# A change to a kernel

A Trainium2 kernel in raw Bass. Each change is traced through the code before it is run; then its result is given, and at the end why.

## The inputs

From the reference program:

~~~python
kernel_name = 'mk_seq_postln_d1_jaxref_r4_19c1e3'
~~~

The reference program's inputs, by name, type and shape:

~~~text
L0_attn_x: float32 [4, 1024, 512]
L0_attn_w_qkv: float32 [512, 6144]
L0_attn_w_o: float32 [2048, 512]
L0_ffn_router_w: float32 [32, 512]
L0_ffn_e_bias: float32 [32]
L0_ffn_W_gate: float32 [32, 512, 256]
L0_ffn_W_up: float32 [32, 512, 256]
L0_ffn_W_down: float32 [32, 256, 512]
L0_ffn_shared_gate: float32 [512, 512]
L0_ffn_shared_up: float32 [512, 512]
L0_ffn_shared_down: float32 [512, 512]
~~~

## The kernel

This version passes the check below. Parts that the changes do not touch are left out, as marked.

~~~python
from contextlib import ExitStack
import concourse.bass as bass
from concourse import mybir
F32 = mybir.dt.float32
F32R = mybir.dt.float32r
U32 = mybir.dt.uint32
BF16 = mybir.dt.bfloat16
ALU = mybir.AluOpType
ACT = mybir.ActivationFunctionType
AX_X = mybir.AxisListType.X
P = 128
NB = 512
HI, LO = 0, 1
# ... lines 14 to 17 left out
    def wait_ge(self, sem, value):
        if not (isinstance(value, int) and value <= 0):
            self.eng.wait_ge(sem, value)
class Chain:
    def __init__(self, eng, sem):
        self.eng, self.sem, self.n = eng, sem, 0
    def then(self, ins):
        ins.then_inc(self.sem, 1)
        self.n += 1
# ... lines 27 to 31 left out
    def step(self, ins):
        self.then(ins)
        self.settle()
RSQRT_SEED = 0x5F3759DF
NEWTON = 3
def ln_rsqrt(dve, link, eps, var, v, g, a, times=1.0):
# ... lines 38 to 41 left out
        link.step(dve.scalar_tensor_tensor(out=a, in0=g, scalar=-0.5, in1=g, op0=ALU.mult, op1=ALU.mult))
        link.step(dve.tensor_tensor(a, a, v, ALU.mult))
        link.step(dve.scalar_tensor_tensor(out=g, in0=a, scalar=1.5, in1=g, op0=ALU.add, op1=ALU.mult))
KEPT = []
class Norm1:
    def __init__(self, nc, ctx, D):
        self.stack = ExitStack()
        KEPT.append(self)
class Handover:
    def __init__(self, nc, ctx, E, D, I, C_SLOTS):
        self.c_slots = C_SLOTS
# ... lines 53 to 59 stand in the diff
    calls = KEPT.pop()
    with calls.stack as ctx:
# ... lines 62 to 68 stand in the diff
    H = w_o.shape[0] // DH
    M = B * H
    C = D // P
    T = S // P
    HALVES = S // NB
    PAIRS = M // 2
    PB = H // 2
    SCALE = float(DH) ** -0.5
    Q, K, V = range(3)
    G = 3 * HALVES
    assert T == 8 and HALVES == 2 and PB == T and C == 4
    N = B * S
    E = router_wT.shape[1]
    I = shared_w[0].shape[1]
    IE = weights[0].shape[2]
    KC, IC, EC = D // P, I // P, IE // P
    TT = NB // P
# ... lines 86 to 97 stand in the diff
    LATE = (1, 3, 5)
    PARTS_OF = {0: 0, 2: 1, 4: 0, 6: 1, 7: 0, 1: 0, 3: 1, 5: 0}
    ROWS_OF = {0: (2, 0), 1: (0, 0), 2: (1, 0), 3: (0, 1), 4: (2, 1), 5: (0, 2)}
    TURN_ORDER = tuple((c, False) for c in range(TURNS)) + tuple((c, True) for c in LATE)
# ... lines 102 to 105 left out
    def sb(name, shape, dt=F32, of=ctx):
        return of.enter_context(nc.sbuf_tensor(name, shape, dt))
    def sem(name):
        return ctx.enter_context(nc.semaphore(name))
    def rounded(tile):
        return tile.bitcast(F32)
    def as_rows(tile):
        return tile.rearrange("p (j d) -> p j d", j=TT)
    xt = sb("xt", [P, 2, 2, C, S], F32R)
# ... lines 115 to 121 stand in the diff
    before = sb("before", [P, P], BF16)
    every = sb("every", [P, P], BF16)
    iota_e = sb("iota_e", [P, E])
# ... lines 125 to 132 stand in the diff
    small = sb("small", [P, 3, TT])
# ... lines 134 to 144 stand in the diff
        cs = sb("cs", [P, 2, S], F32R, of=own_ctx)
        w_sb = sb("w_sb", [P, 2, 3, C, DH], F32R, of=own_ctx)
        wo_raw = sb("wo_raw", [P, 2, D], of=own_ctx)
        wo_sb = sb("wo_sb", [P, 2, 2, D], F32R, of=own_ctx)
        v_sb = sb("v_sb", [P, 2, S], of=own_ctx)
        val2 = sb("val2", [P, 2, 2, S], F32R, of=own_ctx)
        ones = sb("ones", [P, P], F32R, of=own_ctx)
# ... lines 152 to 161 left out
    parts = xt[:, 1].rearrange("p a c s -> p (a c s)").rearrange("p (q a k t) -> p q a k t", q=2, a=2, k=KC)
    wd_sb = parts[:, 1].rearrange("p a k t -> p (a k t)")\
        .rearrange("p (q a k d) -> p q a k d", q=2, a=2, k=EC)
    hb = qk[:, 0].rearrange("p r a s -> p (r a s)").rearrange("p (a k t) -> p a k t", a=2, k=IC)
    s_down = qk[:, 1].rearrange("p r a s -> p (r a s)").rearrange("p (a k i) -> p a k i", a=2, k=KC)
    sg = raws[:, 0:2 * NB].rearrange("p (f t) -> p f t", f=2)
# ... lines 168 to 179 stand in the diff
    o_shift = sb("o_shift", [P, TURNS, TT])
    o_mv = sb("o_mv", [P, TURNS, TT, 2])
# ... lines 182 to 192 stand in the diff
    pair_hi = sb("pair_hi", [P, TT * NG, 2])
    pair_lo = sb("pair_lo", [P, TT * NG, 2])
# ... lines 195 to 199 left out
    gi = sb("gi", [P, TT, 8], U32)
    g_hot = sb("g_hot", [P, TT, TKG, NG])
    g_mask = sb("g_mask", [P, TT, NG])
    masked = sb("masked", [P, TT, E])
# ... lines 204 to 219 stand in the diff
    p_o = psum[:, 6:8]
# ... lines 221 to 226 stand in the diff
    in_w = [sem(f"in_w{r}") for r in range(3)]
# ... lines 228 to 234 left out
    act_w, act_wo, act_x = sem("act_w"), sem("act_wo"), sem("act_x")
# ... lines 236 to 248 stand in the diff
    act_q, dve_st, act_ln = sem("act_q"), sem("dve_st"), sem("act_ln")
    pe_t, act_t, dve_t = sem("pe_t"), sem("act_t"), sem("dve_t")
    pe_r, dve_l, act_r = sem("pe_r"), sem("dve_l"), sem("act_r")
    dve_w, pe_c, dve_e = sem("dve_w"), sem("pe_c"), sem("dve_e")
# ... lines 253 to 256 left out
    in_ex = [[sem(f"in_ex{q}{h}") for h in range(2)] for q in range(2)]
    dve_who = sem("dve_who")
# ... lines 259 to 261 left out
    act_eh, dve_eh, pe_ey, act_ey = sem("act_eh"), sem("dve_eh"), sem("pe_ey"), sem("act_ey")
    in_late = [sem(f"in_late{q}") for q in range(2)]
    in_o = [sem(f"in_o{q}") for q in range(len(out_rows))]
    out_o = [sem(f"out_o{q}") for q in range(len(out_rows))]
    dve_o, act_o = sem("dve_o"), sem("act_o")
    def xt_part(par, part, c, at, size):
        whole = xt[:].rearrange("p a h c t -> p (a h c t)")
        return whole[:, bass.ds(par * (2 * C * S) + at + (part * C * S + c * S), size)]
    w_dram = w_qkv.rearrange("(c p) (r h f) -> p r h c f", p=P, r=3, f=DH)
    wo_dram = w_o.rearrange("(h p) d -> p h d", p=P)
# ... lines 272 to 277 stand in the diff
    def rows_of(dram, c):
        return dram.rearrange("(c j p) d -> c p j d", p=P, j=TT)[c]
# ... lines 280 to 283 left out
    def share(c):
# ... lines 285 to 292 stand in the diff
            [rows_c[:].rearrange("p j d -> p (j d)"), y_sb[:, 0:TT].rearrange("p j d -> p (j d)")][q - 2]
        return flat.rearrange("p (r k i) -> p r k i", r=2, k=KC)
    def down_of(e):
        q = e % RING
        flat = raw_own[:, q, GU:] if q < 2 else \
            [xT_flat[:, 0:EC * D], y_sb[:, TT:TT + EC].rearrange("p j d -> p (j d)")][q - 2]
# ... lines 299 to 327 left out
    def _(sp):
# ... lines 329 to 373 left out
        def load_rows(c):
            q, k = ROWS_OF[c]
            sp.dma_start(rows_buf[q], rows_of(x2, c)).then_inc(in_rows[q], 16)
        def store_x(c):
            on_sp.wait_ge(act_ln, TT * (c + 1))
            sp.dma_start(rows_of(x2, c), shared_rows(c)).then_inc(out_x[c - 6], 16)
        def store_a(c):
            on_sp.wait_ge(dve_a, TT * (share(c) + 1))
            sp.dma_start(rows_of(acc, c), shared_rows(c)).then_inc(out_a[c if c >= 6 else ROWS_OF[c][0]], 16)
# ... lines 383 to 392 left out
        def load_late(c):
# ... lines 394 to 401 left out
            sp.dma_start(x2_late[i % 2], rows_of(x2, c)).then_inc(in_late[i % 2], 16)
        def load_o(c):
            q = OUT_BUF[c]
            on_sp.wait_ge(out_o[q], 16 * OUT_USE[c])
            sp.dma_start(out_rows[q], rows_of(acc, c)).then_inc(in_o[q], 16)
        def store_o(c, tiles=range(TT)):
# ... lines 408 to 410 left out
            at = slice(tiles[0], tiles[-1] + 1)
            sp.dma_start(rows_of(out_v, c)[:, at], out_rows[q][:, at]).then_inc(out_o[q], 16)
# ... lines 413 to 416 left out
        load_w(1, 1)
# ... lines 418 to 425 stand in the diff
            with sp.Fori(2, PB - 1) as k:
# ... lines 427 to 439 left out
        sp.dma_start(r_raw[:], router_wT.rearrange("(k p) e -> p k e", p=P)).then_inc(in_r, 16)
        for h in range(2):
            two = slice(2 * h, 2 * h + 2)
            sp.dma_start(s_raw[:, two], shared_w[2].rearrange("(k p) i -> p k i", p=P)[:, two]).then_inc(in_d[h], 16)
# ... lines 444 to 458 left out
        sp.wait_ge(out_a[2], 32)
# ... lines 460 to 470 stand in the diff
        for e in range(RING - 1, E):
            load_expert(e)
        load_late(1)
        load_late(3)
# ... lines 475 to 480 stand in the diff
        load_late(5)
# ... lines 482 to 494 left out
    def _(pool):
        on_pool = Since(pool)
        def lo_w(m, r):
            on_pool.wait_ge(act_w, 3 * m + r + 1)
            pool.tensor_tensor(w_sb[:, LO, r], w_raw[:, r], rounded(w_sb[:, HI, r]), ALU.subtract)\
                .then_inc(pool_w, 1)
        def lo_wo(m, r):
            on_pool.wait_ge(act_wo, m + 1)
            pool.tensor_tensor(wo_sb[:, r, LO], wo_raw[:, r], rounded(wo_sb[:, r, HI]), ALU.subtract)\
                .then_inc(pool_wo, 1)
        def lo_x(k):
            on_pool.wait_ge(act_x, k + 1)
            par, at = x_piece(k)
            for c in range(C):
                ins = pool.tensor_tensor(xt_part(par, LO, c, at, P), x_raw[:, c],
                                         rounded(xt_part(par, HI, c, at, P)), ALU.subtract)
            ins.then_inc(pool_x, 1)
        def pair(i):
            for s in range(2):
# ... lines 514 to 524 left out
                if not is_last(i):
# ... lines 526 to 546 stand in the diff
                           pattern=[[-1, P]], channel_multiplier=1).then_inc(pool_c, 1)
        pool.affine_select(out=before[:], in_=every[:], compare_op=ALU.is_gt, fill=0.0, base=0,
                           pattern=[[1, P]], channel_multiplier=-1).then_inc(pool_c, 1)
# ... lines 550 to 557 stand in the diff
                lo_w(m, r)
# ... lines 559 to 561 left out
        for h in range(2):
            two = slice(2 * h, 2 * h + 2)
# ... lines 564 to 581 stand in the diff
        for q, times in ((1, 1), (2, 2), (6, 1), (7, 1)):
            pool.wait_ge(out_a[q], 16 * times)
        for e in range(E):
            if e + 4 < E:
                gather(e + 4)
            add(e)
    @block.scalar
    def _(act):
        on_act = Since(act)
# ... lines 591 to 602 left out
        def write_x(c, tiles=range(TT)):
            on_act.wait_ge(dve_st, c + 1)
            for j in tiles:
                at = (c % 2) * TT + j
                act.activation(y_sb[:, at], y_sb[:, at], ACT.Identity, bias=n_shift[:, c % 2, j:j + 1],
                               scale=n_scale[:, c % 2, j:j + 1]).then_inc(act_ln, 1)
        def hi_t(c, j, late=False):
            t = t_index(c, late)
            on_act.wait_ge(pe_t, TT * t + j + 1)
            if split(c, late):
# ... lines 613 to 617 left out
                elif j == 0:
                    on_act.wait_ge(pe_f, IC * {7: 3, 1: 5}.get(c, n - 1))
                to = parts[:, PARTS_OF[c], HI, :, cols(j)]
            else:
                if j == 0:
                    on_act.wait_ge(pe_o, T * PAIRS)
                    on_act.wait_ge(pe_r, c - 1)
# ... lines 625 to 631 stand in the diff
            else:
                on_act.wait_ge(pe_r, c + 1)
                act.activation(prob[:], p_r[:, :, 0], ACT.Sigmoid).then_inc(act_r, 1)
        def sigmoid(n, f):
            on_act.wait_ge(pe_f, IC * n + f + 1)
            if n == 0 and f == 0:
                on_act.wait_ge(pool_w, 3 * M)
            on_act.wait_ge(dve_f1, IC * n + f - 1)
            act.activation(sg[:, f % 2], p_f(f % 2, 0), ACT.Sigmoid).then_inc(act_f, 1)
        def hi_hidden(n, f):
            on_act.wait_ge(dve_f, IC * n + f + 1)
# ... lines 643 to 646 left out
            act.copy(hb[:, HI, f], hf[:, f % 2]).then_inc(act_h, 1)
# ... lines 648 to 650 left out
        def hi_down(e):
            on_act.wait_ge(in_ew[e % RING][2], 16 * (e // RING + 1))
            on_act.wait_ge(pe_ey, 2 * (e - 1))
            act.copy(wd_sb[:, e % 2, HI], down_of(e)).then_inc(act_wd, 1)
        def copy_x(e):
            for b in range(2):
                on_act.wait_ge(pe_et, 2 * e + b + 1)
# ... lines 658 to 663 stand in the diff
            act.activation(esg[:, e % 2], expert_hidden(e, 0), ACT.Sigmoid).then_inc(act_ef, 1)
        def hi_h(e):
            on_act.wait_ge(dve_ef, e + 1)
            on_act.wait_ge(pe_ey, 2 * (e - 1))
            act.copy(ehb[:, e % 2, HI], ehf[:, e % 2]).then_inc(act_eh, 1)
        def weigh_e(e, h):
# ... lines 670 to 676 stand in the diff
            on_act.wait_ge(dve_o, i + 1 + (c == 5 and tiles[0] == 2))
            for j in tiles:
                act.activation(out_rows[q][:, j], out_rows[q][:, j], ACT.Identity,
                               bias=o_shift[:, i, j:j + 1], scale=o_scale[:, i, j:j + 1]).then_inc(act_o, 1)
        def hi_w(m, r):
            on_act.wait_ge(in_w[r], 16 * (m + 1))
            on_act.wait_ge(pe_g, G * (m - 1) + 2 * r + 2)
            act.copy(w_sb[:, HI, r], w_raw[:, r]).then_inc(act_w, 1)
        def hi_wo(m, r, i):
            on_act.wait_ge(in_wo[r], 16 * i)
            on_act.wait_ge(pe_o, T * (i - 1))
            act.copy(wo_sb[:, r, HI], wo_raw[:, r]).then_inc(act_wo, 1)
        def hi_x(k, heads):
            on_act.wait_ge(in_x, 16 * (k - T + 1))
            on_act.wait_ge(pe_g, G * heads)
            par, at = x_piece(k)
            for c in range(C):
                ins = act.copy(xt_part(par, HI, c, at, P), x_raw[:, c])
            ins.then_inc(act_x, 1)
        def hi_g(m, par, g):
# ... lines 697 to 699 left out
            if r == V:
                if g == 4:
                    on_act.wait_ge(dve_v, 2 * (m - 1))
                act.copy(v_sb[:, par, at], p_g[:, g % 2]).then_inc(act_g, 1)
            else:
                if g == 0:
                    on_act.wait_ge(pe_s, T * (m - 1))
                act.activation(qk[:, par, r, HI, at], p_g[:, g % 2], ACT.Copy,
                               scale=SCALE if r == Q else 1.0).then_inc(act_g, 1)
        def hi_cs(m):
            on_act.wait_ge(dve_p, T * (m + 1))
            on_act.wait_ge(pe_cs, 2 * m)
            act.copy(cs[:, HI], colsum[:]).then_inc(act_cs, 1)
        def hi_val(m, r, i):
            on_act.wait_ge(dve_v, 2 * (m + 1))
            on_act.wait_ge(pe_o, T * (i - 1))
            act.copy(val2[:, r, HI], val[:, r]).then_inc(act_val, 1)
# ... lines 717 to 827 left out
        for f in range(IC):
            hidden(4, f)
        on_act.wait_ge(pe_f, IC * 4)
# ... lines 831 to 837 stand in the diff
        for e in range(E):
# ... lines 839 to 883 left out
    def _(dve):
        on_dve = Since(dve)
        tt, ts, stt = dve.tensor_tensor, dve.tensor_scalar, dve.scalar_tensor_tensor
        ro = Chain(dve, ro_c)
# ... lines 888 to 904 left out
        def scale_o(first, turns=1, tiles=range(TT)):
# ... lines 906 to 909 left out
            stt(out=o_shift[:, i, at], in0=o_mv[:, i, at, 0], scalar=-1.0, in1=o_scale[:, i, at],
                op0=ALU.mult, op1=ALU.mult).then_inc(dve_o, turns)
        def lo_t(c, j, late=False):
# ... lines 913 to 915 left out
            tt(two[:, LO], tile_t(t, j), rounded(two[:, HI]), ALU.subtract).then_inc(dve_t, 1)
        def add_logits(c):
            on_dve.wait_ge(pe_r, c + 1)
            on_dve.wait_ge(act_r, c)
            dve.tensor_reduce(logit[:], p_r.rearrange("p t a e -> p t e a"), AX_X, ALU.add).then_inc(dve_l, 1)
# ... lines 921 to 938 left out
        def choose_experts(c):
# ... lines 940 to 942 left out
            ro.then(tt(masked[:].rearrange("p t (g i) -> p (t g) i", i=GE),
                       sc[:].rearrange("p t (g i) -> p (t g) i", i=GE),
                       g_mask[:].rearrange("p t g -> p (t g)").unsqueeze(2).to_broadcast([P, TT * NG, GE]),
                       ALU.mult))
            ro.settle_idle(spare[:])
            for j in range(TT):
                ro.then(dve.max(e8[:, j], masked[:, j]))
            ro.settle_idle(spare[:])
            for j in range(TT):
# ... lines 952 to 988 stand in the diff
            if n == 0 and f == 0:
                on_dve.wait_ge(pool_x, T * (B + 1))
            tt(hf[:, f % 2], sg[:, f % 2], p_f(f % 2, 0), ALU.mult).then_inc(dve_f1, 1)
            on_dve.wait_ge(dve_f1, IC * n + f + 1)
            tt(hf[:, f % 2], hf[:, f % 2], p_f(f % 2, 1), ALU.mult).then_inc(dve_f, 1)
        def lo_hidden(n, f):
            on_dve.wait_ge(act_h, IC * n + f + 1)
            tt(hb[:, LO, f], hf[:, f % 2], rounded(hb[:, HI, f]), ALU.subtract).then_inc(dve_h, 1)
        def add_shared(u, j):
# ... lines 998 to 1002 left out
            else:
                rows = shared_rows(u)
                if u >= 6:
                    on_dve.wait_ge(out_x[u - 6], 16)
            tt(rows[:, j], rows[:, j], p_f(j // 2, j % 2), ALU.add).then_inc(dve_a, 1)
        def lo_down(e):
            on_dve.wait_ge(act_wd, e + 1)
            tt(wd_sb[:, e % 2, LO], down_of(e), rounded(wd_sb[:, e % 2, HI]), ALU.subtract).then_inc(dve_wd, 1)
        def times_e(e):
            on_dve.wait_ge(act_ef, e + 1)
            on_dve.wait_ge(act_eh, e - 1)
            tt(ehf[:, e % 2], esg[:, e % 2], expert_hidden(e, 0), ALU.mult).then_inc(dve_ef1, 1)
            on_dve.wait_ge(dve_ef1, e + 1)
            on_dve.wait_ge(pe_ef, 2 * (e + 1))
            tt(ehf[:, e % 2], ehf[:, e % 2], expert_hidden(e, 1), ALU.mult).then_inc(dve_ef, 1)
        def lo_h(e):
            on_dve.wait_ge(act_eh, e + 1)
            tt(ehb[:, e % 2, LO], ehf[:, e % 2], rounded(ehb[:, e % 2, HI]), ALU.subtract).then_inc(dve_eh, 1)
# ... lines 1021 to 1128 left out
        lo_hidden(0, 2)
        for j in range(6, 8):
            add_y(PAIRS, j)
        dve.wait_ge(act_s, 1)
# ... lines 1133 to 1139 stand in the diff
        lo_t(2, 1)
        choose_groups(0)
# ... lines 1142 to 1153 left out
        weigh(1)
        for n, u in enumerate(EARLY[1:3], 1):
# ... lines 1156 to 1161 stand in the diff
            times(n, 1)
# ... lines 1163 to 1168 stand in the diff
            lo_t(u + 2, 1)
            choose_groups(u + 1)
            times(n, 3)
            choose_experts(u + 1)
            lo_hidden(n, 3)
            lo_t(u + 2, 2)
            lo_t(u + 2, 3)
# ... lines 1176 to 1181 stand in the diff
        choose_groups(6)
        times(3, 0)
# ... lines 1184 to 1186 left out
        lo_hidden(3, 0)
        choose_experts(6)
        times(3, 1)
        lo_t(7, 2)
        lo_t(7, 3)
# ... lines 1192 to 1197 stand in the diff
        choose_groups(7)
        times(3, 3)
        choose_experts(7)
        lo_hidden(3, 3)
# ... lines 1202 to 1215 stand in the diff
            lo_down(e)
            times_e(e)
# ... lines 1218 to 1274 left out
    def _(pe):
        on_pe = Since(pe)
        def turn(c, j, late=False):
# ... lines 1278 to 1285 left out
            else:
                q, k = ROWS_OF[c]
# ... lines 1288 to 1294 stand in the diff
                on_pe.wait_ge(act_e, T * M)
            elif t == TURNS and j < 2:
# ... lines 1297 to 1303 left out
            for k in range(KC):
                ins = pe.transpose(tile_t(t, j)[:, k], rows[:, j, cols(k)], ident[:])
            ins.then_inc(pe_t, 1)
        def logits(c):
            if c == 0:
                on_pe.wait_ge(dve_y, T * PAIRS)
                on_pe.wait_ge(dve_s, 1)
            else:
                if split(c - 1, False):
                    on_pe.wait_ge(dve_l, share(c - 1) + 1)
                else:
                    on_pe.wait_ge(act_r, c)
            if split(c, False):
                on_pe.wait_ge(dve_t, TT * (share(c) + 1))
                x = parts[:, PARTS_OF[c]]
                for j in range(TT):
                    for k in range(KC):
                        pe.matmul(p_r[:, j], x[:, HI, k, cols(j)], r_sb[:, k], start=(k == 0), stop=False)
                        ins = pe.matmul(p_r[:, j, 0], x[:, LO, k, cols(j)], r_sb[:, k, HI], start=False,
                                        stop=(k == KC - 1))
            else:
                on_pe.wait_ge(act_t, TT * (c + 1))
                for j in range(TT):
                    for k in range(KC):
                        ins = pe.matmul(p_r[:, j, 0], xT_plain[:, k, cols(j)], r_raw[:, k],
# ... lines 1329 to 1336 stand in the diff
                if j < TT:
                    terms += [(before, j, k) for k in range(TOPK)]
# ... lines 1339 to 1344 stand in the diff
                on_pe.wait_ge(dve_t, TT * (n + 1))
                if n == 0 and f == 0:
                    on_pe.wait_ge(pool_x, T * (B + 1))
                elif n == 0 and f == 1:
                    on_pe.wait_ge(act_e, T * M - 1)
                elif f >= 2:
                    on_pe.wait_ge(dve_f, IC * n + f - 1)
                elif n == len(EARLY):
                    on_pe.wait_ge(dve_ef, E - 1 + f)
                else:
                    on_pe.wait_ge(dve_a, TT * (n - 1) + 2 * f + 2)
            for i in of:
                r, k, (a, b) = i // (KC * len(PASSES)), i // len(PASSES) % KC, PASSES[i % len(PASSES)]
                at = slice(r * I + f * P, r * I + f * P + P)
                ins = pe.matmul(p_f(f % 2, r), s_gu[:, a, k, at], parts[:, PARTS_OF[u], b, k],
                                start=(k == 0 and (a, b) == PASSES[0]),
                                stop=(k == KC - 1 and (a, b) == PASSES[-1]))
            if of[-1] == 2 * KC * len(PASSES) - 1:
                ins.then_inc(pe_f, 1)
        def down_part(j, chunks):
            for k in chunks:
                for a, b in PASSES:
                    ins = pe.matmul(p_f(j // 2, j % 2), hb[:, a, k, cols(j)], s_down[:, b, k],
                                    start=(k == 0 and (a, b) == PASSES[0]),
                                    stop=(k == IC - 1 and (a, b) == PASSES[-1]))
            if k == IC - 1:
                ins.then_inc(pe_d, 1)
        def down(n):
            if n == 0:
                on_pe.wait_ge(pool_s, 2)
            on_pe.wait_ge(dve_h, IC * (n + 1) - 1)
            for j in range(TT):
                if j == 2:
                    on_pe.wait_ge(dve_f, IC * (n + 1))
                down_part(j, range(IC - 1))
            on_pe.wait_ge(dve_h, IC * (n + 1))
            for j in range(TT):
                down_part(j, [IC - 1])
        def transposes(e):
            for h in range(2):
                on_pe.wait_ge(in_ex[e % 2][h], 16 * (e // 2 + 1))
            for b in range(2):
                on_pe.wait_ge(act_et, 2 * (e - 1) + b + 1)
                for k in range(2 * b, 2 * b + 2):
                    for h in range(2):
                        at = (k % 2) * C_SLOTS + h * HALF
                        ins = pe.transpose(p_t[:, b, at:at + HALF], xg[:, e % 2, h, k * P:k * P + P],
                                           ident[0:HALF, 0:HALF])
                ins.then_inc(pe_et, 1)
        def expert_gate_up(e):
# ... lines 1395 to 1398 left out
            for r in range(2):
                on_pe.wait_ge(in_ew[e % RING][r], 16 * (e // RING + 1))
                for ic in range(EC):
                    for k in range(KC):
                        ins = pe.matmul(expert_hidden(e, r)[:, ic * C_SLOTS:(ic + 1) * C_SLOTS],
# ... lines 1404 to 1406 left out
        def expert_down(e):
            on_pe.wait_ge(dve_wd, e + 1)
            on_pe.wait_ge(dve_eh, e + 1)
            for h in range(2):
                on_pe.wait_ge(act_ey, 2 * (e - 1) + h + 1)
                for ic in range(EC):
                    at = ic * C_SLOTS + h * HALF
                    for a, b in PASSES:
                        ins = pe.matmul(psum[0:HALF, 6 + h], ehb[:, e % 2, a, at:at + HALF], wd_sb[:, e % 2, b, ic],
# ... lines 1416 to 1418 left out
        def project(m, par, g, batch_par):
# ... lines 1420 to 1424 left out
            for c in range(C):
                for a, b in PASSES:
                    ins = pe.matmul(p_g[:, g % 2], w_sb[:, a, r, c],
# ... lines 1428 to 1431 left out
        def scores(n, par, t):
# ... lines 1433 to 1436 left out
            for a, b in PASSES:
                for half in range(HALVES):
                    keys = slice(half * NB, half * NB + NB)
                    ins = pe.matmul(p_s[:, t % 2, keys], qk[:, par, Q, a, at], qk[:, par, K, b, keys],
                                    start=((a, b) == PASSES[0]), stop=((a, b) == PASSES[-1]))
            ins.then_inc(pe_s, 1)
        def spread(m):
            on_pe.wait_ge(dve_cs, m + 1)
            for half in range(HALVES):
                at = slice(half * NB, half * NB + NB)
                for part in (HI, LO):
                    ins = pe.matmul(p_o[:, half], ones[:], cs[:, part, at],
                                    start=(part == HI), stop=(part == LO))
                ins.then_inc(pe_cs, 1)
        def out_tile(i, j):
# ... lines 1452 to 1456 left out
            for r in range(2):
                for a, b in PASSES:
                    ins = pe.matmul(p_o[:, j % 2], val2[:, r, a, at], wo_sb[:, r, b],
# ... lines 1460 to 1514 left out
        logits(1)
# ... lines 1516 to 1518 left out
        count(0)
# ... lines 1520 to 1532 stand in the diff
            turn(u + 2, 1)
            gate_up(n, 3)
# ... lines 1535 to 1540 stand in the diff
        turn(7, 0)
        turn(7, 1)
        gate_up(3, 1)
# ... lines 1544 to 1559 stand in the diff
        for e in range(E):
# ... lines 1561 to 1593 left out
def build(nc, x, xT, w_qkv, w_o, router_wT, e_bias, w_gate, w_up, w_down, gate_T, up_T, down_T, out):
    B, S, D = x.shape
    N, E = B * S, w_gate.shape[0]
    a, b = N_EXPERTS_FACTOR
    c_slots = -(-a * N // (b * E))
    def scratch(name, shape):
        return nc.dram_tensor(name, shape, F32, kind="Internal").ap()
    y, x2, acc = (scratch(n, (N, D)) for n in ("y_rows", "x2_rows", "acc_rows"))
    table = scratch("slot_table", (E * c_slots, 2))
    weights = (w_gate, w_up, w_down)
    with ExitStack() as ctx:
        norm1 = Norm1(nc, ctx, x.shape[2])
# ... lines 1606 to 1637 left out
    args.append(nc.dram_tensor("out_rows", x.shape, F32, kind="ExternalOutput").ap())
# ... lines 1639 to 1641 left out
~~~

## The check

Each version is built for the chip and then run in the instruction-level simulator with its race detector on. The run must end, and the outputs must be finite and agree with the reference within bounds. A version can fail by a data race, a semaphore race, a deadlock, NaN or inf, wrong values, a read of memory that it has not written, or a refusal by the build. The simulator fills memory that was never written with NaN and refuses most reads of bytes that still belong to an earlier tile.

## Change 1, to the kernel above

~~~diff
--- before.py
+++ after.py
@@ -53,7 +53,7 @@
 def attention(nc, norm1, x, xT, w_qkv, w_o, y):
     norm1.attention = (x, xT, w_qkv, w_o)
 def route_and_share(nc, norm1, ready, y, router_wT, e_bias, gate_T, up_T, down_T, weights, x2, acc, table, C_SLOTS):
-    norm1.routing = (router_wT, e_bias, (gate_T, up_T, down_T), x2, table)
+    norm1.routing = (router_wT, e_bias, (gate_T, up_T, down_T))
 def experts(nc, ready, weights, x2, acc, C_SLOTS):
     KEPT[-1].experts = (weights, C_SLOTS)
 def last_norm(nc, acc, out):
@@ -62,7 +62,7 @@
         layer(nc, ctx, calls, acc, out)
 def layer(nc, ctx, calls, acc, out):
     x, xT, w_qkv, w_o = calls.attention
-    router_wT, e_bias, shared_w, x2, table = calls.routing
+    router_wT, e_bias, shared_w = calls.routing
     weights, C_SLOTS = calls.experts
     B, S, D = x.shape
     DH = 128
@@ -86,12 +86,10 @@
     TURNS = N // NB
     TOPK, NG, TKG, GE, ROUTED = 4, 8, 3, E // 8, 2.5
     HALF = C_SLOTS // 2
-    COLS = 2 * E
-    NOBODY = 2.0 * N
+    NOBODY = 2 * N
     RING = 4
     GU = 2 * KC * IE
     WORDS = GU + EC * D
-    UNDER_WAY = 2
     EPS = 1e-5
     assert KC == 4 and IC == 4 and EC == 2 and GE == 4 and TURNS == 8 and 2 * I == S
     EARLY = (0, 2, 4, 6, 7)
@@ -115,7 +113,7 @@
     qk = sb("qk", [P, 2, 2, 2, S], F32R)
     raws = sb("raws", [P, 4 * NB])
     y_sb = sb("y_sb", [P, T, D])
-    rows_a = sb("rows_a", [P, TT, D])
+    rows_a_own = sb("rows_a", [P, TT * D + 4 * E])
     rows_b = sb("rows_b", [P, TT, D])
     rows_c = sb("rows_c", [P, TT, D])
     ident = sb("ident", [P, P])
@@ -125,8 +123,6 @@
     iota_g = sb("iota_g", [P, NG])
     bias = sb("bias", [P, E])
     taken = sb("taken", [P, E])
-    token = sb("token", [P, TT, TOPK])
-    empty = sb("empty", [P, COLS * HALF // P, 2])
     bn = sb("bn", [P, TT, 6])
     n_mean = sb("n_mean", [P, 2, TT])
     n_square = sb("n_square", [P, 2, TT])
@@ -134,11 +130,12 @@
     spare = sb("spare", [P, 1])
     n_scale = sb("n_scale", [P, 2, TT])
     n_shift = sb("n_shift", [P, 2, TT])
-    aligned = sb("aligned", [P, 104])
+    aligned = sb("aligned", [P, 72])
+    rows_a = as_rows(rows_a_own[:, 0:TT * D])
     by_two = lambda tile: tile.rearrange("p j d -> p (j d)").rearrange("p (a s) -> p a s", a=2)
     w_raw = raws[:, 0:3 * C * DH].rearrange("p (r c f) -> p r c f", r=3, c=C)
     x_raw = raws[:, 3 * C * DH:4 * C * DH].rearrange("p (c t) -> p c t", c=C)
-    ex = by_two(rows_a[:])
+    ex = by_two(rows_a)
     val = by_two(rows_b[:])
     with ExitStack() as own_ctx:
         colsum = sb("colsum", [P, S], of=own_ctx)
@@ -168,12 +165,21 @@
     hf = raws[:, 2 * NB:4 * NB].rearrange("p (f t) -> p f t", f=2)
     raw_own = sb("raw_own", [P, 2, WORDS])
     xT_flat = sb("xT_flat", [P, TT * D])
+    exT = sb("exT", [P, 2, KC, C_SLOTS])
+    with ExitStack() as table_ctx:
+        place_hot = sb("place_hot", [P, TT * TOPK, C_SLOTS], BF16, of=table_ctx)
+        named_hot = sb("named_hot", [P, TT * TOPK, 2, E], BF16, of=table_ctx)
+        dense = sb("dense", [P, 2, TT, E], of=table_ctx)
+        tmp = sb("tmp", [P, TT, TOPK, E], of=table_ctx)
     ehb = sb("ehb", [P, 2, 2, EC * C_SLOTS], F32R)
-    exT = sb("exT", [P, 2, KC, C_SLOTS])
     esg = sb("esg", [P, 2, EC * C_SLOTS])
     ehf = sb("ehf", [P, 2, EC * C_SLOTS])
-    slots = sb("slots", [HALF, 2 * E, 2])
-    who = sb("who", [HALF, 2 * E], U32)
+    found = sb("found", [HALF, 2, 2, E])
+    named = sb("named", [HALF, 2, 2, E])
+    who = sb("who", [HALF, 2, E], U32)
+    slot_w = sb("slot_w", [HALF, E, 2])
+    iota_s = sb("iota_s", [P, C_SLOTS])
+    names = sb("names", [P, TURNS * TT * TOPK, 2])
     r_raw = sb("r_raw", [P, KC, E])
     r_sb = sb("r_sb", [P, KC, 2, E], F32R)
     o_scale = sb("o_scale", [P, TURNS, TT])
@@ -182,11 +188,11 @@
     o_small = sb("o_small", [P, 2, TURNS, TT])
     s_raw = raw_own[:, 0, 0:KC * I].rearrange("p (k i) -> p k i", k=KC)
     xT_plain = xT_flat[:].rearrange("p (k t) -> p k t", k=KC)
-    rows_buf = [rows_a[:], rows_b[:], rows_c[:]]
-    xg = rows_a[0:HALF].rearrange("p (q h) d -> p q h d", q=2)
+    rows_buf = [rows_a, rows_b[:], rows_c[:]]
+    xg = rows_a_own[0:HALF].rearrange("p (q h d) -> p q h d", q=2, h=2)
     yo = rows_b[0:HALF].rearrange("p (q h) d -> p q h d", q=2)
     x2_late = [as_rows(raw_own[:, q, 0:TT * D]) for q in range(2)]
-    out_rows = [rows_c[:], y_sb[:, 0:TT], as_rows(xT_flat[:]), rows_a[:], rows_b[:], y_sb[:, TT:2 * TT]]
+    out_rows = [rows_c[:], y_sb[:, 0:TT], as_rows(xT_flat[:]), rows_a, rows_b[:], y_sb[:, TT:2 * TT]]
     logit = sb("logit", [P, TT, E])
     prob = sb("prob", [P, TT, E])
     sc = sb("sc", [P, TT, E])
@@ -204,16 +210,11 @@
     e8 = sb("e8", [P, TT, 8])
     ei = sb("ei", [P, TT, 8], U32)
     hot = sb("hot", [P, TT, TOPK, E], BF16)
-    tmp = sb("tmp", [P, TT, TOPK, E])
-    wk = sb("wk", [P, TT, TOPK])
+    mask = sb("mask", [P, TT, E])
     wsum = sb("wsum", [P, TT])
     winv = sb("winv", [P, TT])
     pos = sb("pos", [P, TT, E])
     pos_k = sb("pos_k", [P, TT, TOPK])
-    second = sb("second", [P, TT, TOPK])
-    column = sb("column", [P, TT, TOPK])
-    slot = sb("slot", [P, 2, TT, TOPK], U32)
-    entry = sb("entry", [P, 2, TT, TOPK, 2])
     psum = ctx.enter_context(nc.psum_tensor("banks", [P, 8, NB], F32))
     p_s = psum[:, 0:4].rearrange("p (a h) t -> p a (h t)", a=2)
     p_g = psum[:, 4:6]
@@ -221,6 +222,7 @@
     p_t = psum[:, 2:4]
     p_r = psum[:, 6, 0:TT * 2 * E].rearrange("p (t a e) -> p t a e", t=TT, a=2)
     p_c = psum[:, 7]
+    p_k = psum[0:HALF, 7, (TT + 1) * E:(TT + 1) * E + 4 * E].rearrange("p (h v e) -> p h v e", h=2, v=2)
     p_y = psum[:, 6:8]
     def p_f(b, r):
         return psum[:, (4, 0)[b] + r]
@@ -236,13 +238,12 @@
     dve_m, dve_r, dve_p, dve_g = sem("dve_m"), sem("dve_r"), sem("dve_p"), sem("dve_g")
     dve_cs, dve_v, dve_val, dve_y, dve_1 = sem("dve_cs"), sem("dve_v"), sem("dve_val"), sem("dve_y"), sem("dve_1")
     pool_w, pool_wo, pool_x = sem("pool_w"), sem("pool_wo"), sem("pool_x")
-    in_r, in_b, out_e = sem("in_r"), sem("in_b"), sem("out_e")
+    in_r, in_b, out_w = sem("in_r"), sem("in_b"), sem("out_w")
     in_d = [sem(f"in_d{h}") for h in range(2)]
     in_rows = [sem(f"in_rows{q}") for q in range(3)]
     out_x = [sem(f"out_x{q}") for q in range(2)]
     out_a = {q: sem(f"out_a{q}") for q in (1, 2, 6, 7)}
-    out_t = [sem(f"out_t{q}") for q in range(UNDER_WAY)]
-    in_t = sem("in_t")
+    pool_k, pe_k, dve_k, act_wt = sem("pool_k"), sem("pe_k"), sem("dve_k"), sem("act_wt")
     act_s, dve_s, pool_s = sem("act_s"), sem("dve_s"), sem("pool_s")
     pool_i, pool_c = sem("pool_i"), sem("pool_c")
     ro_c, ln_c = sem("ro_c"), sem("ln_c")
@@ -272,6 +273,8 @@
     xT_dram = xT.rearrange("(c p) (n t) -> p n c t", p=P, t=P)
     gu_dram = [shared_w[r].rearrange("(c p) (n t) -> p n c t", p=P, t=P) for r in range(2)]
     x_rows = x.rearrange("b (j p) d -> p b j d", p=P)
+    x2_wide = nc.dram_tensor("x2_wide", (N, D + E), F32, kind="Internal").ap()
+    x2, weights_of = x2_wide[:, 0:D], x2_wide[:, D:D + E]
     x2_rows = x2.rearrange("(b j p) d -> p b j d", p=P, j=T)
     acc_rows = acc.rearrange("(b j p) d -> p b j d", p=P, j=T)
     out_v = out.rearrange("b s d -> (b s) d")
@@ -285,8 +288,6 @@
         return SHARE_ORDER.index(c)
     def shared_rows(c):
         return y_sb[:, (c - 6) * TT:(c - 5) * TT] if c >= 6 else rows_buf[ROWS_OF[c][0]]
-    def scattered(q, n):
-        return (n - q + UNDER_WAY - 1) // UNDER_WAY
     def gate_up_of(e):
         q = e % RING
         flat = raw_own[:, q, 0:GU] if q < 2 else \
@@ -418,8 +419,6 @@
         for j in range(T):
             load_y(0, j)
         sp.dma_start(bias[:], e_bias.partition_broadcast(P)).then_inc(in_b, 16)
-        sp.wait_ge(pool_c, 2)
-        sp.dma_start(table.rearrange("(p n) w -> p n w", p=P), empty[:]).then_inc(out_e, 16)
         for b in range(B - 1):
             pair(b, 0)
             pair(b, 1)
@@ -460,11 +459,6 @@
         sp.wait_ge(pe_r, 6)
         load_expert(2)
         store_a(6)
-        for q in range(2):
-            sp.wait_ge(out_x[q], 16)
-        for q in range(UNDER_WAY):
-            sp.wait_ge(out_t[q], 16 * scattered(q, TURNS * TT * TOPK))
-        sp.dma_start(slots[:], table.rearrange("(p n) w -> p n w", p=HALF)).then_inc(in_t, 16)
         store_a(7)
         for q in (6, 7):
             sp.wait_ge(out_a[q], 16)
@@ -475,6 +469,7 @@
         for h in range(2):
             sp.wait_ge(out_ey[h], 16 * E)
         sp.wait_ge(pe_ef, 2 * E)
+        sp.wait_ge(act_wt, E)
         sp.wait_ge(act_wd, E)
         sp.wait_ge(dve_wd, E)
         load_o(0)
@@ -526,21 +521,21 @@
                     lo_w(n + 2, V)
         def gather(e):
             on_pool.wait_ge(pe_et, 2 * (e - 1))
+            on_pool.wait_ge(act_wt, e - 1)
             for h in range(2):
-                pool.indirect_dma_start(xg[:, e % 2, h], None, x2,
-                                        bass.IndirectOffsetOnAxis(who[:, 2 * e + h:2 * e + h + 1], 0),
+                pool.indirect_dma_start(xg[:, e % 2, h], None, x2_wide,
+                                        bass.IndirectOffsetOnAxis(who[:, h, e:e + 1], 0),
                                         bounds_check=N - 1, oob_is_err=False).then_inc(in_ex[e % 2][h], 16)
         def add(e):
             for h in range(2):
                 on_pool.wait_ge(act_ey, 2 * e + h + 1)
                 for g in range(2):
                     on_pool.wait_ge(out_ey[g], 16 * e)
-                pool.indirect_dma_start(acc, bass.IndirectOffsetOnAxis(who[:, 2 * e + h:2 * e + h + 1], 0),
+                pool.indirect_dma_start(acc, bass.IndirectOffsetOnAxis(who[:, h, e:e + 1], 0),
                                         yo[:, e % 2, h], None, bounds_check=N - 1, oob_is_err=False,
                                         compute_op=ALU.add).then_inc(out_ey[h], 16)
         pool.memset(ident[:], 0.0).then_inc(pool_i, 1)
         pool.memset(every[:], 1.0).then_inc(pool_i, 1)
-        pool.memset(empty[:], NOBODY).then_inc(pool_c, 1)
         pool.memset(taken[:], 0.0).then_inc(pool_c, 1)
         pool.wait_ge(pool_i, 2)
         pool.affine_select(out=ident[:], in_=ident[:], compare_op=ALU.not_equal, fill=1.0, base=0,
@@ -550,8 +545,6 @@
         pool.iota(iota_e[:], [[1, E]], base=0, channel_multiplier=0,
                   allow_small_or_imprecise_dtypes=True).then_inc(pool_c, 1)
         pool.iota(iota_g[:], [[1, NG]], base=0, channel_multiplier=0,
-                  allow_small_or_imprecise_dtypes=True).then_inc(pool_c, 1)
-        pool.iota(token[:], [[P, TT], [0, TOPK]], base=-NB, channel_multiplier=1,
                   allow_small_or_imprecise_dtypes=True).then_inc(pool_c, 1)
         for m in range(2):
             for r in range(3):
@@ -564,18 +557,19 @@
             pool.wait_ge(act_s, 2 + h)
             pool.tensor_tensor(s_down[:, LO, two], s_raw[:, two], rounded(s_down[:, HI, two]),
                                ALU.subtract).then_inc(pool_s, 1)
-        pool.wait_ge(out_e, 16)
+        pool.iota(iota_s[:], [[1, C_SLOTS]], base=0, channel_multiplier=0,
+                  allow_small_or_imprecise_dtypes=True).then_inc(pool_k, 1)
+        pool.iota(names[:, :, 0], [[0, TURNS * TT * TOPK]], base=1, channel_multiplier=1,
+                  allow_small_or_imprecise_dtypes=True).then_inc(pool_k, 1)
+        pool.iota(names[:, :, 1].rearrange("p (t k) -> p t k", k=TOPK), [[1, TURNS * TT], [0, TOPK]], base=0,
+                  channel_multiplier=0, allow_small_or_imprecise_dtypes=True).then_inc(pool_k, 1)
         for c in range(TURNS):
-            on_pool.wait_ge(dve_e, c + 1)
-            for j in range(TT):
-                for k in range(TOPK):
-                    i = (c * TT + j) * TOPK + k
-                    on_pool.wait_ge(out_t[i % UNDER_WAY], 16 * (i // UNDER_WAY))
-                    pool.indirect_dma_start(
-                        table, bass.IndirectOffsetOnAxis(slot[:, c % 2, j, k:k + 1], 0),
-                        entry[:, c % 2, j, k], None,
-                        bounds_check=C_SLOTS * E - 1, oob_is_err=False).then_inc(out_t[i % UNDER_WAY], 16)
+            on_pool.wait_ge(dve_w, 2 * c + 2)
+            pool.dma_start(rows_of(weights_of, c), dense[:, c % 2]).then_inc(out_w, 16)
         pool.wait_ge(pe_t, TT * 6)
+        for q in range(2):
+            pool.wait_ge(out_x[q], 16)
+        pool.wait_ge(out_w, 16 * TURNS)
         pool.wait_ge(dve_who, 1)
         for e in range(4):
             gather(e)
@@ -625,7 +619,7 @@
                 to = xT_plain[:, :, cols(j)]
             act.copy(to, tile_t(t, j)).then_inc(act_t, 1)
         def sigmoid_r(c):
-            on_act.wait_ge(dve_w, c)
+            on_act.wait_ge(dve_w, 2 * c)
             if split(c, False):
                 on_act.wait_ge(dve_l, share(c) + 1)
                 act.activation(prob[:], logit[:], ACT.Sigmoid).then_inc(act_r, 1)
@@ -658,6 +652,9 @@
                 if b == 0:
                     on_act.wait_ge(pe_ef, 2 * (e - 1))
                 act.copy(exT[:, e % 2, 2 * b:2 * b + 2], transposed(b)).then_inc(act_et, 1)
+            for h in range(2):
+                on_act.wait_ge(in_ex[e % 2][h], 16 * (e // 2 + 1))
+            act.copy(slot_w[:, e], xg[:, e % 2, :, D + e]).then_inc(act_wt, 1)
         def sigmoid_e(e):
             on_act.wait_ge(pe_ef, 2 * e + 1)
             on_act.wait_ge(dve_ef1, e - 1)
@@ -670,7 +667,7 @@
             on_act.wait_ge(pe_ey, 2 * e + h + 1)
             on_act.wait_ge(out_ey[h], 16 * (e - 1))
             act.activation(yo[:, e % 2, h], p_y[0:HALF, h], ACT.Copy,
-                           scale=slots[:, 2 * e + h, 1:2]).then_inc(act_ey, 1)
+                           scale=slot_w[:, e, h:h + 1]).then_inc(act_ey, 1)
         def write_o(c, tiles=range(TT)):
             q = OUT_BUF[c]
             i = OUT_ORDER.index(c)
@@ -831,7 +828,6 @@
         hi_down(0)
         copy_x(0)
         copy_x(1)
-        on_act.wait_ge(in_t, 16)
         on_act.wait_ge(out_a[1], 16)
         sigmoid_e(0)
         hi_h(0)
@@ -952,37 +948,48 @@
                 ro.then(dve.max_index(ei[:, j], e8[:, j], masked[:, j]))
             ro.settle()
         def weigh(c):
-            par = c % 2
             on_dve.wait_ge(pe_c, c)
-            for q in range(UNDER_WAY):
-                on_dve.wait_ge(out_t[q], 16 * scattered(q, TT * TOPK * max(c - 1, 0)))
+            on_dve.wait_ge(out_w, 16 * (c - 1))
             ro.step(tt(hot[:], ei[:, :, 0:TOPK].unsqueeze(3).to_broadcast([P, TT, TOPK, E]),
                        iota_e[:].unsqueeze(1).unsqueeze(1).to_broadcast([P, TT, TOPK, E]), ALU.is_equal))
-            ro.step(tt(tmp[:], hot[:], prob[:].unsqueeze(2).to_broadcast([P, TT, TOPK, E]), ALU.mult))
-            ro.step(dve.tensor_reduce(wk[:], tmp[:], AX_X, ALU.add))
             dve.nop().then_inc(dve_w, 1)
-            ro.step(dve.tensor_reduce(wsum[:], wk[:], AX_X, ALU.add))
+            ro.step(dve.tensor_reduce(mask[:], hot[:].rearrange("p t k e -> p t e k"), AX_X, ALU.max))
+            ro.step(tt(mask[:], mask[:], prob[:], ALU.mult))
+            ro.step(dve.tensor_reduce(wsum[:], mask[:], AX_X, ALU.add))
             ro.step(ts(winv[:], wsum[:], 1e-20, None, ALU.add))
             ro.step(dve.reciprocal(wsum[:], winv[:]))
-            ro.step(tt(wk[:], wk[:], wsum[:].unsqueeze(2).to_broadcast([P, TT, TOPK]), ALU.mult))
-            ro.then(ts(entry[:, par, :, :, 1], wk[:], ROUTED, None, ALU.mult))
-            ro.step(ts(token[:], token[:], float(NB), None, ALU.add))
-            ro.then(dve.tensor_copy(entry[:, par, :, :, 0], token[:]))
+            stt(out=dense[:, c % 2], in0=mask[:], scalar=ROUTED, in1=wsum[:].unsqueeze(2).to_broadcast([P, TT, E]),
+                op0=ALU.mult, op1=ALU.mult).then_inc(dve_w, 1)
         def place(c):
-            par = c % 2
+            i = slice(c * TT * TOPK, (c + 1) * TT * TOPK)
             counts = p_c[:, 0:(TT + 1) * E].rearrange("p (t e) -> p t e", e=E)
+            on_dve.wait_ge(pe_k, c)
+            on_dve.wait_ge(pool_k, 3)
+            tt(named_hot[:], hot[:].rearrange("p t k e -> p (t k) e").unsqueeze(2)
+               .to_broadcast([P, TT * TOPK, 2, E]),
+               names[:, i].unsqueeze(3).to_broadcast([P, TT * TOPK, 2, E]), ALU.mult).then_inc(dve_e, 1)
             on_dve.wait_ge(pe_c, c + 1)
             ro.step(tt(pos[:], counts[:, 0:TT], taken[:].unsqueeze(1).to_broadcast([P, TT, E]), ALU.add))
             ro.then(tt(taken[:], taken[:], counts[:, TT], ALU.add))
             ro.step(tt(tmp[:], hot[:], pos[:].unsqueeze(2).to_broadcast([P, TT, TOPK, E]), ALU.mult))
             ro.step(dve.tensor_reduce(pos_k[:], tmp[:], AX_X, ALU.add))
-            ro.then(ts(second[:], pos_k[:], float(HALF), None, ALU.is_ge))
-            ro.step(ts(column[:], ei[:, :, 0:TOPK], 2.0, None, ALU.mult))
-            ro.step(stt(out=column[:], in0=second[:], scalar=float(1 - HALF * COLS), in1=column[:],
+            tt(place_hot[:], pos_k[:].rearrange("p t k -> p (t k)").unsqueeze(2)
+               .to_broadcast([P, TT * TOPK, C_SLOTS]),
+               iota_s[:].unsqueeze(1).to_broadcast([P, TT * TOPK, C_SLOTS]), ALU.is_equal).then_inc(dve_e, 1)
+        def collect(c):
+            on_dve.wait_ge(pe_k, c + 1)
+            if c == 0:
+                dve.tensor_copy(found[:], p_k).then_inc(dve_k, 1)
+            else:
+                on_dve.wait_ge(dve_k, c)
+                tt(found[:], found[:], p_k, ALU.add).then_inc(dve_k, 1)
+        def name():
+            on_dve.wait_ge(dve_k, TURNS)
+            ro.then(stt(out=named[:, :, 0], in0=found[:, :, 1], scalar=float(P), in1=found[:, :, 0],
                         op0=ALU.mult, op1=ALU.add))
-            ro.step(stt(out=slot[:, par], in0=pos_k[:], scalar=float(COLS), in1=column[:],
-                        op0=ALU.mult, op1=ALU.add))
-            dve.nop().then_inc(dve_e, 1)
+            ro.step(ts(named[:, :, 1], found[:, :, 0], 0.0, float(NOBODY + 1), ALU.is_equal, ALU.mult))
+            stt(out=who[:], in0=named[:, :, 0], scalar=-1.0, in1=named[:, :, 1], op0=ALU.add, op1=ALU.add)\
+                .then_inc(dve_who, 1)
         def times(n, f):
             on_dve.wait_ge(act_f, IC * n + f + 1)
             on_dve.wait_ge(act_h, IC * n + f - 1)
@@ -1133,7 +1140,7 @@
         tt(r_sb[:, :, LO], r_raw[:], rounded(r_sb[:, :, HI]), ALU.subtract).then_inc(dve_s, 1)
         times(0, 3)
         lo_hidden(0, 3)
-        dve.wait_ge(pool_c, 7)
+        dve.wait_ge(pool_c, 5)
         dve.wait_ge(in_b, 16)
         add_logits(0)
         lo_t(2, 0)
@@ -1156,6 +1163,8 @@
             add_logits(u)
             choose_groups(u)
             times(n, 0)
+            if u == 2:
+                collect(0)
             place(u - 1)
             lo_hidden(n, 0)
             choose_experts(u)
@@ -1163,6 +1172,7 @@
             weigh(u)
             lo_hidden(n, 1)
             times(n, 2)
+            collect(u - 1)
             lo_hidden(n, 2)
             place(u)
             lo_t(u + 2, 0)
@@ -1176,6 +1186,7 @@
             weigh(u + 1)
             for j in range(TT):
                 add_shared(u, j)
+            collect(u)
             if u == 2:
                 scale_x(7)
         add_logits(6)
@@ -1192,6 +1203,7 @@
         weigh(6)
         lo_hidden(3, 1)
         times(3, 2)
+        collect(5)
         place(6)
         lo_hidden(3, 2)
         add_logits(7)
@@ -1202,14 +1214,18 @@
         weigh(7)
         for j in range(TT):
             add_shared(6, j)
+        collect(6)
         times(4, 0)
         place(7)
         lo_hidden(4, 0)
-        for f in range(1, IC):
-            times(4, f)
-            lo_hidden(4, f)
-        dve.wait_ge(in_t, 16)
-        dve.tensor_copy(who[:], slots[:, :, 0]).then_inc(dve_who, 1)
+        times(4, 1)
+        lo_hidden(4, 1)
+        times(4, 2)
+        collect(7)
+        name()
+        lo_hidden(4, 2)
+        times(4, 3)
+        lo_hidden(4, 3)
         for j in range(TT):
             add_shared(7, j)
         for e in range(E):
@@ -1288,7 +1304,7 @@
                 on_pe.wait_ge(in_rows[q], 16 * (k + 1))
                 rows = rows_buf[q]
             if t == 0 and j < 2:
-                on_pe.wait_ge(pool_c, 7)
+                on_pe.wait_ge(pool_c, 5)
                 on_pe.wait_ge(act_g, G * M)
                 on_pe.wait_ge(dve_g, 4 * M)
             elif t == 1 and j < 2:
@@ -1329,8 +1345,9 @@
                                         start=(k == 0), stop=(k == KC - 1))
             ins.then_inc(pe_r, 1)
         def count(c):
-            on_pe.wait_ge(dve_w, c + 1)
-            on_pe.wait_ge(dve_e, c)
+            on_pe.wait_ge(dve_w, 2 * c + 1)
+            on_pe.wait_ge(dve_e, 2 * c)
+            on_pe.wait_ge(dve_k, c)
             for j in range(TT + 1):
                 to = p_c[:, j * E:j * E + E]
                 terms = [(every, i, k) for i in range(min(j, TT)) for k in range(TOPK)]
@@ -1339,6 +1356,15 @@
                 for n, (mask, i, k) in enumerate(terms):
                     ins = pe.matmul(to, mask[:], hot[:, i, k], start=(n == 0), stop=(n == len(terms) - 1))
             ins.then_inc(pe_c, 1)
+        def fill(c):
+            on_pe.wait_ge(dve_e, 2 * c + 2)
+            on_pe.wait_ge(dve_k, c)
+            for h in range(2):
+                for i in range(TT * TOPK):
+                    ins = pe.matmul(p_k[:, h].rearrange("p v e -> p (v e)"), place_hot[:, i, h * HALF:(h + 1) * HALF],
+                                    named_hot[:, i].rearrange("p v e -> p (v e)"),
+                                    start=(i == 0), stop=(i == TT * TOPK - 1))
+            ins.then_inc(pe_k, 1)
         def gate_up(n, f, of=range(2 * KC * len(PASSES))):
             u = SHARE_ORDER[n]
             if of[0] == 0:
@@ -1520,13 +1546,16 @@
         logits(2)
         for n, u in enumerate(EARLY[1:3], 1):
             gate_up(n, 0)
-            count(u - 1)
+            if u == 2:
+                fill(0)
             turn(u + 1, 0)
             turn(u + 1, 1)
+            count(u - 1)
             gate_up(n, 1)
             turn(u + 1, 2)
             turn(u + 1, 3)
             gate_up(n, 2)
+            fill(u - 1)
             logits(u + 1)
             count(u)
             turn(u + 2, 0)
@@ -1535,6 +1564,7 @@
             turn(u + 2, 2)
             turn(u + 2, 3)
             down(n)
+            fill(u)
             logits(u + 2)
         gate_up(3, 0)
         count(5)
@@ -1544,16 +1574,19 @@
         turn(7, 2)
         turn(7, 3)
         gate_up(3, 2)
+        fill(5)
+        logits(7)
         count(6)
-        logits(7)
         gate_up(3, 3)
         down(3)
+        fill(6)
         gate_up(4, 0)
         count(7)
-        for f in range(1, IC):
-            gate_up(4, f)
+        gate_up(4, 1)
+        gate_up(4, 2)
+        fill(7)
+        gate_up(4, 3)
         down(4)
-        on_pe.wait_ge(dve_e, TURNS)
         transposes(0)
         transposes(1)
         expert_gate_up(0)
~~~

### Trace

1. Diff in order.
- `norm1.routing` and `layer` drop `x2` and `table`.
- `COLS` and `UNDER_WAY` go; `NOBODY` becomes the integer `2 * N`.
- `rows_a` becomes a view of `rows_a_own`, [P, TT*D + 4*E]. `token` and `empty` go; `aligned` shrinks.
- `exT` moves up. `place_hot`, `named_hot`, `dense` and `tmp` share bytes with the later `ehb`, `esg`, `ehf`. New: `found`, `named`, `slot_w`, `iota_s`, `names`; `who` changes shape.
- `xg` has D+E columns. `mask` is new; the slot and entry tiles go. `p_k` is in bank 7.
- Semaphores: `out_e`, `out_t`, `in_t` go; `out_w`, `pool_k`, `pe_k`, `dve_k`, `act_wt` come.
- `x2` and `weights_of` become slices of DRAM `x2_wide`.
- SP loses the table fill, table read and two `out_x` waits, and gains `act_wt`.
- Pool: `gather` waits on `act_wt`; three iotas; eight stores of `dense` replace the scatters; `out_x` and `out_w` waits.
- ACT: `sigmoid_r` waits for 2c; `copy_x` copies the weights; `weigh_e` reads `slot_w`; the `in_t` wait goes.
- DVE: `weigh` and `place` are rewritten; `collect` and `name` are new; `pool_c` target 5.
- PE: `count` has new waits, `fill` is new, order moves, and the `dve_e` wait goes.

2. Numbers. GE == 4 gives E = 32; NB = 512 and TURNS == 8 give N = 4096; D = 512 and TT = 4. The factor behind `C_SLOTS` is not printed. `expert_hidden` and `p_t` hold two `C_SLOTS` runs in a 512-column bank, so C_SLOTS appears to be at most 256. `rows_a_own` has 2048 + 128 = 2176 columns = 4 × 544, so `xg` splits exactly.

3. Overlay. With C = C_SLOTS, `place_hot` takes 32C bytes, `named_hot` 2048, `dense` 1024, `tmp` 2048: 32C + 5120. The later `ehb`, `esg`, `ehf` take 64C, which covers that for C ≥ 160. Could `sigmoid_e(0)` overwrite `dense` during its store? Its `pe_ef` input needs `transposes(0)`, hence `in_ex`, hence gathers issued after `pool.wait_ge(out_w, 16 * TURNS)`. That closes it. PE readers end before `expert_gate_up(0)` because matmuls complete in order. For smaller C the layout cannot be settled here.

4. Names. `names[..., 0]` is p+1 (at most 128), `names[..., 1]` is the tile number (0 to 31); both are exact in bf16. A slot has one matching token, so `found` holds those numbers. `who` = 128·t + (p+1) − 1, the row. An empty slot gives 0 − 1 + 8193 = 8192, above N−1, and is skipped. A position ≥ C_SLOTS matches no `iota_s` value and drops out.

5. Bank 7. `count` uses columns 0–159, `fill` 160–287. Could `count(c)` run while `collect(c-1)` reads? It waits `dve_k >= c` and `dve_e >= 2c`. `fill(c)` waits `dve_e >= 2c+2`, after the `p_c` reads in `place(c)`. For c = 0, 1, 7 the targets are 2, 4, 16, matching two increments per place. Each fill group finishes before the next start flag, so cleared bits harm no open sum. `collect(7)` precedes `lo_down(0)`, on which `expert_down(0)` waits.

6. Order for deadlock. DVE at u=2: `collect(0)`, `place(1)`, `weigh(2)`, `collect(1)`, `place(2)`. PE: `fill(0)`, `count(1)`, `fill(1)`, `count(2)`. Each collect has its fill before it, and `count(1)` needs only `collect(0)`. The tail `fill(7)`, `collect(7)`, `name` runs likewise. The printed order shows no cycle.

7. The `dense` buffers. `weigh(c)` writes `dense[:, c % 2]` and adds the second `dve_w`, reaching 2c+2. Pool runs `on_pool.wait_ge(dve_w, 2 * c + 2)` and then `pool.dma_start(rows_of(weights_of, c), dense[:, c % 2]).then_inc(out_w, 16)`. DVE protects reuse by `on_dve.wait_ge(out_w, 16 * (c - 1))`.
- c=0 and c=1: no wait. Stores 0 and 1 are issued at `dve_w` 2 and 4.
- c=2: DVE waits for 16, meaning store 0. Is store 1 already able to increment? It was released by `weigh(1)`, and Pool never waits for `out_w` in this loop. So 16 can come from store 1, or from a mixture.
- c=5: the wait is for 64; stores 0 to 4 are issued, maximum 80. The 64 need not include all of store 3.
- c=7: the wait is for 96 with 112 possible.

8. Does queue order close this? Both stores go out on Pool's queue. The Trainium skill's DMA page says engines finish independently, and that two DMAs in flight on one semaphore can satisfy the wait for the earlier one before it has landed; it asks for one semaphore per in-flight slot. The old code used `out_t[i % UNDER_WAY]` with a wait before each reuse, and `in_ex`, `in_rows`, `out_rows` are also split by slot. The new loop has neither the split nor a wait. The `count`, `dve_e` and `pe_k` chains carry no store completion. The question stays open and becomes a fault: wait 16 in `weigh(2)` can be met by different increments, after which `dense[:, 0]` may be overwritten while store 0 reads it.

9. DRAM `x2_wide`. Pool waits both `out_x` and `out_w` 128 before `gather(0)`. That last wait counts all eight stores, so it is sound. Rows 0 to 5 reach Pool through `pe_t` 24.

10. `xg` reuse. `gather(2)` waits `pe_et >= 2` and `act_wt >= 1`; `gather(3)` waits 4 and 2. The ACT copy waits `in_ex` at `16 * (e // 2 + 1)`, and no later increment comes before `act_wt`. `slot_w` is read only after `pe_ey`, which descends from `hi_h(e)`, issued after `copy_x(e)`.

11. Unwritten tail. Columns 2048–2175 of `rows_a_own` have no writer but `gather` for q=1, h=1. If expert 1 left slots empty, `transposes(1)` would read them unwritten. Average load is 4096·4/32 = 512 against at most 256 slots, so they are probably full. This is data dependent, and late.

12. Weighing. The arithmetic, bank 7 and the gather chain hold. The shared `out_w` is reached at turn 2, well before any gather, and does not depend on data. A detector that treated Pool's queue as ordered would let it through; otherwise a semaphore race is expected, with the data race on `dense` behind it.

Verdict before the run: it fails with a semaphore race (chance of passing: 24 in 100).

### Result

The version failed with a semaphore race.

~~~text
SemaphoreRace: DVE (I-9256) waits for semaphore $155 out_w >= 16, which can be met by Pool (I-1896) (incremented it to 16) and also by Pool (I-1898) (incremented it to 32): on hardware the wait may pass after either.
~~~

## Trying a fix

Steps 7 and 8 found this: DVE I-9256 is the `out_w >= 16` wait of `weigh(2)`, and I-1896 and I-1898 are likely stores 0 and 1. A repair can give each `dense` slot its own count; the final Pool wait must then cover both.

~~~diff
--- before.py
+++ after.py
@@ -239,5 +239,6 @@
     dve_cs, dve_v, dve_val, dve_y, dve_1 = sem("dve_cs"), sem("dve_v"), sem("dve_val"), sem("dve_y"), sem("dve_1")
     pool_w, pool_wo, pool_x = sem("pool_w"), sem("pool_wo"), sem("pool_x")
-    in_r, in_b, out_w = sem("in_r"), sem("in_b"), sem("out_w")
+    in_r, in_b = sem("in_r"), sem("in_b")
+    out_w = [sem(f"out_w{q}") for q in range(2)]
     in_d = [sem(f"in_d{h}") for h in range(2)]
     in_rows = [sem(f"in_rows{q}") for q in range(3)]
@@ -566,9 +567,10 @@
         for c in range(TURNS):
             on_pool.wait_ge(dve_w, 2 * c + 2)
-            pool.dma_start(rows_of(weights_of, c), dense[:, c % 2]).then_inc(out_w, 16)
+            pool.dma_start(rows_of(weights_of, c), dense[:, c % 2]).then_inc(out_w[c % 2], 16)
         pool.wait_ge(pe_t, TT * 6)
         for q in range(2):
             pool.wait_ge(out_x[q], 16)
-        pool.wait_ge(out_w, 16 * TURNS)
+        for q in range(2):
+            pool.wait_ge(out_w[q], 16 * (TURNS // 2))
         pool.wait_ge(dve_who, 1)
         for e in range(4):
@@ -950,5 +952,5 @@
         def weigh(c):
             on_dve.wait_ge(pe_c, c)
-            on_dve.wait_ge(out_w, 16 * (c - 1))
+            on_dve.wait_ge(out_w[c % 2], 16 * (c // 2))
             ro.step(tt(hot[:], ei[:, :, 0:TOPK].unsqueeze(3).to_broadcast([P, TT, TOPK, E]),
                        iota_e[:].unsqueeze(1).unsqueeze(1).to_broadcast([P, TT, TOPK, E]), ALU.is_equal))
~~~

`weigh(c)` now waits for 16 * (c // 2) on its own parity. Store c is released only by the second `dve_w` of `weigh(c)`, after that wait, so only earlier stores of that slot can fill it. Pool ends on 64 and 64, four stores each. One semaphore is added. The larger risk is a fault further on, such as empty slots over the unwritten tail of `rows_a_own`, or the overlay at small C_SLOTS; passing is more likely than not. Chance of passing: 75 in 100.

The patched version produced NaN or inf.

~~~text
NonfiniteError: banks has 7680 nan elements, 18.75%
~~~

### A second try, on top of the first

The `out_w` race no longer shows; a fault that it hid does. The message counts 7680 NaN of 40960 elements of `banks`. Likely C_SLOTS is 160: `transposed(b)` then has 128 × 320 = 40960. `xg` with q=1, h=1 starts at column 3 × 544 = 1632 of `rows_a_own`, so its 512 row columns end at 2143, and 2048 to 2143 lie in the tail that the change added, which only a gather writes. A skipped slot leaves those 96 columns unwritten; 96 × 80 = 7680 is those columns over all 80 slots of that half. `slot_w[:, e]` reads column 2145 for expert 1, in the same tail. Every tail byte needs a finite value before the first gather. One Pool memset supplies it for both readers, and the `pool_k` wait orders it before `dve_who`.

~~~diff
--- before.py
+++ after.py
@@ -559,4 +559,5 @@
             pool.tensor_tensor(s_down[:, LO, two], s_raw[:, two], rounded(s_down[:, HI, two]),
                                ALU.subtract).then_inc(pool_s, 1)
+        pool.memset(rows_a_own[:, TT * D:], 0.0).then_inc(pool_k, 1)
         pool.iota(iota_s[:], [[1, C_SLOTS]], base=0, channel_multiplier=0,
                   allow_small_or_imprecise_dtypes=True).then_inc(pool_k, 1)
@@ -967,5 +968,5 @@
             counts = p_c[:, 0:(TT + 1) * E].rearrange("p (t e) -> p t e", e=E)
             on_dve.wait_ge(pe_k, c)
-            on_dve.wait_ge(pool_k, 3)
+            on_dve.wait_ge(pool_k, 4)
             tt(named_hot[:], hot[:].rearrange("p t k e -> p (t k) e").unsqueeze(2)
                .to_broadcast([P, TT * TOPK, 2, E]),
~~~

The tail is zero before any gather: `place` waits for four `pool_k` increments, `name` follows, and Pool waits on `dve_who`. A skipped slot then holds zeros or older finite rows, and its result goes to row 8192, which the bounds check drops. The target 4 matches one memset and three iotas. No space is added, and at 160 slots the overlay fits exactly: 10240 bytes. What remains is a later race or wrong values in the expert part, which had not run before. Chance of passing: 85 in 100.

The patched version passed the check.

The run confirms both repairs together; the patched version was not run on a chip. It cures both faults and gives up no part of the change. "Every tail byte needs a finite value" is too broad: partitions from `HALF` up and columns 2144, 2146 and so on are never read. "which had not run before" is too strong, since the first try reached `banks` with NaN. `C_SLOTS` 160 is inferred from the count.

## Why change 1 failed

First fault. The Trainium skill's DMA page gives the rule: engines finish independently, two DMAs in flight on one semaphore can fill each other's count, and one semaphore per in-flight slot is needed. The kernel before the change had `out_t[i % UNDER_WAY]` with a Pool wait before each reuse, and exact counts in `weigh`.

A chip could be harmed too. Within one ring the increment of store 1 comes after the read of store 0, but nothing is ordered across engines. A count of 16 can therefore hold two increments from some engines and none from one that still reads for store 0. `dense[:, 0]` could then be overwritten under that read, putting wrong weights in `x2_wide` (not run).

Second fault. The rule is the simulator's: it fills memory never written with NaN, and a gather that skips a row by `bounds_check` writes nothing for it. The transpose against `ident` carries the NaN of a skipped slot into `banks`. Before the change `xg` lay wholly within the [P, TT, D] tile `rows_a`, which row loads had filled, so a skipped slot held old finite rows.

The trace in hindsight. The verdict before the run was right, and steps 7 and 8 decided it. Step 8 has one slip in a name: `out_rows` is a list of buffers, and the semaphores split by slot for them are `in_o` and `out_o`. The argument does not depend on it.

The first message settles the doubt in step 12: for this wait the checker does not take the two increments of `out_w` from Pool's queue as ordered.

Step 11 named the second fault and then set it aside with "they are probably full". The run of the first try shows otherwise: its NaN count fits `transposes(1)` with all 80 slots in the second half of expert 1 empty. An average load above the capacity says nothing of a single expert. The step also left out that `slot_w` reads the same tail.

The same count makes 160 the likely value of `C_SLOTS`, which is the least at which the layout of step 3 covers its overlay. The factor itself is not printed. The `hi_h` order in step 10 rests partly on left-out lines.

To carry over. Where buffers that DMA stores read are reused in turn, check for each reuse wait whether another store, beyond those whose increments it counts, adds to the same semaphore without being ordered after that wait or after the increments that it counts; if so the count does not identify the store. When a gather buffer grows past the bytes that earlier loads filled, give the new bytes that are read a value, since a skipped row leaves them as they were.
